# A change to a kernel

A Trainium2 kernel in raw Bass. Each change is traced through the code before it is run; then its result is given, and at the end why.

## The inputs

From the reference program:

~~~python
kernel_name = 'mk_hybrid_d1_jaxref_r4_1b2991'
~~~

The reference program's inputs, by name, type and shape:

~~~text
L0_attn_a_x: float32 [2, 1024, 1024]
L0_attn_a_w_attn: float32 [3072, 1024]
L0_attn_a_w_proj: float32 [1024, 1024]
L0_attn_a_adapter_wte: float32 [10, 1024]
L0_attn_a_gating: float32 [1]
L0_attn_b_Wqk_w: float32 [256, 1024]
L0_attn_b_Wqk_b: float32 [256]
L0_attn_b_Wv_w: float32 [128, 1024]
L0_attn_b_Wv_b: float32 [128]
L0_attn_b_Wo_w: float32 [1024, 128]
L0_attn_b_Wo_b: float32 [1024]
L0_ffn_W_base: float32 [1024, 1024]
L0_ffn_b_base: float32 [1024]
L0_ffn_W_router: float32 [8, 1024]
L0_ffn_b_router: float32 [8]
L0_ffn_lora_A: float32 [8, 1024, 16]
L0_ffn_lora_B: float32 [8, 16, 1024]
~~~

## The kernel

This version passes the check below. Parts that the changes do not touch are left out, as marked.

~~~python
from contextlib import ExitStack
import concourse.bass as bass
from concourse import mybir
F32 = mybir.dt.float32
F32R = mybir.dt.float32r
BF16 = mybir.dt.bfloat16
ALU = mybir.AluOpType
ACT = mybir.ActivationFunctionType
AX = mybir.AxisListType
P = 128
B = 2
T = 1024
C = 1024
TT = T // P
CC = C // P
HALF = 512
NH, HD = 32, 32
G = NH * HD // P
AK = 10
NE, R = 8, 16
NHB, HDB = 8, 16
GB = NHB // 4
EPS = 1e-5
MASKED = -1e30
SCALE_A = HD ** -0.5
SCALE_ADAPTER = C ** -0.5
SCALE_B_OUT = (NHB * HDB) ** -0.5
# ... lines 28 to 34 stand in the diff
        if causal:
            order = ((0, 1), (1, 1), (7, 1), (0, 0), (2, 1), (6, 1), (3, 1), (2, 0), (5, 1), (4, 1), (1, 0), (3, 0))
# ... lines 37 to 53 left out
        self.last = [max(i for i, c in enumerate(self.main) if c[1] // HALF == h) for h in range(2)]
HA, HB = Heads(True), Heads(False)
def build_program(nc, x_in, w_qkv, w_proj, adapter, gating, rope_cos, rope_sin, w_base, b_base, w_lora_in,
                  b_router, w_lora_out, wb_qkv, bb_qkv, wb_out, bb_out, out):
    with ExitStack() as ctx:
        top = nc.sbuf_usable_end
        class Region:
            def __init__(self, start):
                self.at = start
            def __call__(self, name, shape, dtype):
                n = 2 if dtype == BF16 else 4
                for s in shape[1:]:
                    n *= s
                t = nc.alloc_sbuf_tensor_at(name, shape, dtype, offset=self.at)
                self.at += (n + 31) // 32 * 32
                assert self.at <= top, (name, self.at, top)
                return t
            def split(self, name, shape):
                return [self(f"{name}_{s}", shape, F32R) for s in ("hi", "lo")]
        def sem(name):
            return ctx.enter_context(nc.semaphore(name))
        def scratch(name, shape):
            return nc.dram_tensor(name, shape, F32, kind="Internal").ap()
        def raw(ap):
            return ap.bitcast(F32)
        keep = Region((nc.sbuf_base + 31) // 32 * 32)
        ident = keep("ident", [P, P], F32)
# ... lines 81 to 87 left out
        xt = keep.split("xt", [P, CC, T])
        dense = Region(keep.at)
        X = dense("X", [P, TT, C], F32)
        over_w = dense.at
        w = dense.split("w", [P, CC, HALF])
        w_raw = dense("w_raw", [P, CC, HALF], F32)
        lb = dense.split("lb", [P, C])
        lb_raw = dense("lb_raw", [P, C], F32)
        la = dense.split("la", [P, CC, P + NE])
        la_raw = dense("la_raw", [P, CC, P + NE], F32)
        h_sb = dense("h_sb", [P, T], F32)
        hw = dense.split("hw", [P, T])
        bias_row = dense("bias_row", [P, C], F32)
# ... lines 101 to 103 left out
        early = Region(over_w + 3 * CC * HALF * 4)
        at_raw = early("at_raw", [P, CC, AK], F32)
        at = early.split("at", [P, CC, AK])
# ... lines 107 to 113 stand in the diff
        rs = norm("rs", [P, 4, TT], F32)
        adp = Region(over_w)
        asc = adp("asc", [P, AH, T], F32)
        av = adp.split("av", [P, G, P])
        pa = adp.split("pa", [P, AH, T])
        a_e = adp("a_e", [P, 2, NH, AK], F32)
        a_s = adp("a_s", [P, 2, 4, NH], F32)
# ... lines 121 to 151 stand in the diff
        asc_dram = scratch("asc_dram", [B, G * 4 * AK, T])
        rd_dram = scratch("rd_dram", [B, G, 4, T])
        av_dram = [scratch(f"av_dram_{s}", [P, G, P]) for s in ("hi", "lo")]
        x_dram = scratch("x_dram", [B, P, TT, C])
# ... lines 156 to 159 left out
        c_in, at_in = sem("c_in"), sem("at_in")
        sw_in, sw_hi, sw_lo = sem("sw_in"), sem("sw_hi"), sem("sw_lo")
# ... lines 162 to 171 stand in the diff
                self.m_ready, self.mh_done = sem(f"{n}m_ready"), sem(f"{n}mh_done")
# ... lines 173 to 176 left out
                self.pv_done, self.y_tmp, self.y_done = sem(f"{n}pv_done"), sem(f"{n}y_tmp"), sem(f"{n}y_done")
                self.aux, self.w_in = sem(f"{n}aux"), sem(f"{n}w_in")
                self.w_hi, self.w_lo = sem(f"{n}w_hi"), sem(f"{n}w_lo")
                self.proj_done, self.raw_in = sem(f"{n}proj_done"), sem(f"{n}raw_in")
                self.src_hi, self.src_lo = sem(f"{n}src_hi"), sem(f"{n}src_lo")
# ... lines 182 to 184 left out
        SA, SB = AttentionSems("a_"), AttentionSems("b_")
        tab_in = sem("tab_in")
        turned, sin_done, cos_done, rope_done = sem("turned"), sem("sin_done"), sem("cos_done"), sem("rope_done")
# ... lines 188 to 197 left out
        class DenseSems:
            def __init__(self, n, parts):
                self.w_in = [sem(f"{n}w_in{i}") for i in range(parts)]
                self.w_hi, self.w_lo = sem(f"{n}w_hi"), sem(f"{n}w_lo")
# ... lines 202 to 214 stand in the diff
            settle(eng)
            eng.drain().then_inc(phase_done, 1)
            eng.wait_ge(phase_done, 5 * PHASES * b + 5 * (ph + 1))
            settle(eng)
# ... lines 219 to 289 stand in the diff
            if i == 0:
# ... lines 291 to 296 left out
        def pe_max(pe, H, S, b, g, v, first=False, last=False):
# ... lines 298 to 300 left out
            if i == 1 and not (first and v == 1):
# ... lines 302 to 304 left out
                pe.transpose(max_bank(n)[0:TT, 0:P], m_part[:, (j - 1) % 2, 0:TT], ident[:]).then_inc(S.max_ready, 1)
# ... lines 306 to 321 left out
        def dve_max(dve, H, S, b, g, v, first=False, last=False):
# ... lines 323 to 349 left out
        def sp_max_rows(sp, H, S, b, g, h, last=False):
# ... lines 351 to 354 left out
        def sp_stack(sp, H, S, b, g, h, first=False):
# ... lines 356 to 370 left out
        def pe_scores(pe, H, S, b, g, k, first=False):
# ... lines 372 to 385 left out
        def act_exp(act, H, S, b, g, k, ring, first=False):
# ... lines 387 to 393 left out
        def act_hi(act, H, S, b, g, k, ring, first=False):
# ... lines 395 to 406 left out
        def pe_pv(pe, H, S, b, g, k, ring, first=False):
# ... lines 408 to 431 left out
        def act_y(act, H, S, b, g, j, half, first=False):
# ... lines 433 to 452 left out
        Q_SLOTS, K_SLOTS, V_SLOTS = range(2, 10), range(11, 19), range(21, 29)
# ... lines 454 to 461 left out
        def pe_a_part(pe, b, g, p, first=False):
# ... lines 463 to 477 left out
        def dve_a_adapter_keys(dve, b, g, first=False):
# ... lines 479 to 488 left out
        def act_a_values(act, b, g, part, first=False):
# ... lines 490 to 501 left out
        def act_a_copy_out(act, b, g, p, first=False):
# ... lines 503 to 514 left out
            elif p == 1:
                act.wait_ge(SA.src_lo, 2 * G * b + 2 * g + 1)
                act.copy(turn[:], AUX).then_inc(SA.raw_in, 1)
            else:
                act.wait_ge(SA.src_lo, 2 * G * b + 2 * g + 2)
                act.copy(turn[0:4 * AK, :], AUX[0:4 * AK, :]).then_inc(asc_in, 1)
        def act_a_rope_hi(act, b, g, p):
            act.wait_ge(rope_done, 2 * G * b + 2 * g + p + 1)
            act.wait_ge(SA.stk_in[3], 96 * (G * b + g))
            act.copy(src[p][0][:], turn[:]).then_inc(SA.src_hi, 1)
        def dve_a_rope(dve, b, g, p):
            n = 2 * G * b + 2 * g + p
            dve.wait_ge(SA.raw_in, n + 1)
            dve.wait_ge(rope_done, n)
            settle(dve)
# ... lines 530 to 544 stand in the diff
            settle(sp)
            sp.dma_start(wq_raw[:], w_qkv[g, p]).then_inc(SA.w_in, 16)
        def pool_a_weights(pool, b, g, p, first=False):
            n = 3 * G * b + 3 * g + p
            pool.wait_ge(SA.w_in, 16 * n + 16)
# ... lines 550 to 552 left out
            pool.tensor_copy(wq[p][0][:], wq_raw[:]).then_inc(SA.w_hi, 1)
            pool.wait_ge(SA.w_hi, n + 1)
            pool.tensor_tensor(wq[p][1][:], wq_raw[:], raw(wq[p][0][:]), ALU.subtract).then_inc(SA.w_lo, 1)
# ... lines 556 to 584 left out
        def sp_a_adapter_store(sp, b, g):
            sp.wait_ge(asc_in, G * b + g + 1)
            settle(sp)
            sp.dma_start(asc_dram[b, bass.ts(g, 4 * AK), :], turn[0:4 * AK, :]).then_inc(asc_out, 16)
        def pe_a_group(pe, b, g, first, more):
            parts = []
# ... lines 591 to 660 left out
        def pool_a_group(pool, b, g, first, more):
            if not first:
# ... lines 663 to 669 stand in the diff
        def sp_a_group(sp, b, g, first, more):
# ... lines 671 to 685 left out
        def groups(eng, b, body):
            body(eng, b, 0, True, G - 1)
            with eng.Fori(1, G - 2) as g:
                body(eng, b, g, False, 2)
# ... lines 690 to 703 stand in the diff
            sp_a_result_store(sp, b, G - 1)
            sp.wait_ge(yt_out, 16 * (G * b + G))
            settle(sp)
            sp.wait_ge(asc_out, 16 * (G * b + G))
        def pool_a(pool, b):
            pool.memset(raw(kst[96:98, :, :]), 1.0).then_inc(SA.fill, 1)
            pool.wait_ge(SA.fill, 2 * b + 1)
            settle(pool)
# ... lines 712 to 725 stand in the diff
                    mm = pe.matmul(o, a, x, start=start, stop=stop)
# ... lines 727 to 749 left out
        def dve_a(dve, b):
# ... lines 751 to 756 stand in the diff
            for v in range(HA.lead):
# ... lines 758 to 762 left out
        CH_ROWS = [min(3, G - 3 * c) * 4 * AK for c in range(AH)]
        def sp_adapter(sp, b):
# ... lines 765 to 767 left out
            for s in range(2):
                sp.dma_start(raw(av[s][:]), av_dram[s]).then_inc(av_in, 16)
# ... lines 770 to 774 left out
        def pe_adapter(pe, b):
# ... lines 776 to 796 left out
            for g in range(G):
                c, rows = g // 3, CH_ROWS[g // 3]
# ... lines 799 to 843 left out
        def dve_adapter_lo(dve, b, t):
            dve.wait_ge(ad_phi, TT * b + t + 1)
            for (bank, lo), (_, hi) in zip(adapter_views(t, 1), adapter_views(t, 0)):
                last = dve.tensor_tensor(lo, bank, raw(hi), ALU.subtract)
            last.then_inc(ad_plo, 1)
        def act_adapter(act, b):
            for t in range(TT):
# ... lines 851 to 855 left out
                for bank, hi in adapter_views(t, 0):
                    last = act.copy(hi, bank)
                last.then_inc(ad_phi, 1)
            for g in range(G):
                act.wait_ge(ad_y, G * b + g + 1)
                act.copy(xt[0][:, g, :], y_sum[:, g % 2, :]).then_inc(ad_hi, 1)
        def pool_adapter(pool, b):
            for g in range(G):
                pool.wait_ge(ad_hi, G * b + g + 1)
                pool.tensor_tensor(xt[1][:, g, :], y_sum[:, g % 2, :], raw(xt[0][:, g, :]),
                                   ALU.subtract).then_inc(ad_lo, 1)
        class Dense:
            def __init__(self, name, b, f=0):
                self.ffn = name == "ffn"
                self.wide = name != "wo"
                self.S = SD if self.wide else SO
                self.cc = CC if self.wide else 1
# ... lines 873 to 949 stand in the diff
            def done(ins):
# ... lines 951 to 978 left out
            done(dve.tensor_copy(spread.rearrange("p (e r) -> p e r", r=R),
                                 t0.unsqueeze(2).broadcast_to([P, TT * NE, R])))
# ... lines 981 to 1015 stand in the diff
                    for a, x in PRODUCTS:
                        for h in range(2):
                            mm = pe.matmul(banks[0:m, bank + h, :], la[a][:, c, rows], xt[x][:, c, h * HALF:(h + 1) * HALF],
# ... lines 1019 to 1026 left out
        def pe_turn_weights(pe, f):
# ... lines 1028 to 1030 left out
            for t in range(TT):
                mm = pe.transpose(AUX[:, t * P:(t + 1) * P], spread[:, t * P:(t + 1) * P], ident[:])
            mm.then_inc(f_wt, 1)
        def pe_dense(pe, b, d):
# ... lines 1035 to 1072 stand in the diff
                settle(sp)
                sp.dma_start(wq_raw[:], wb_qkv[p]).then_inc(SB.w_in, 16)
# ... lines 1075 to 1240 left out
        def dve_setup(dve):
# ... lines 1242 to 1250 left out
            for j in range(4):
                rows, cols = slice(32 * j, 32 * j + 32), slice(AK * j, AK * j + AK)
                dve.tensor_copy(ak_all[rows, :, 0, cols], turned_keys[rows]).then_inc(s_tr, 1)
            dve.wait_ge(s_tr, 5)
            for j in range(4):
                rows, cols = slice(32 * j, 32 * j + 32), slice(AK * j, AK * j + AK)
                dve.tensor_tensor(ak_all[rows, :, 1, cols], turned_keys[rows], raw(ak_all[rows, :, 0, cols]), ALU.subtract)
            dve.wait_ge(s_av, 1)
            dve.tensor_tensor(avs[1][:], akv[:, 1, :], raw(avs[0][:]), ALU.subtract).then_inc(s_av, 1)
        def pe_setup(pe):
# ... lines 1261 to 1271 left out
            for g in range(G):
                mm = pe.transpose(banks[:, 2, g * AK:(g + 1) * AK], akv[:, 0, g * P:(g + 1) * P], ident[0:AK, 0:AK])
# ... lines 1274 to 1310 stand in the diff
        @block.scalar
# ... lines 1312 to 1319 left out
def kernel(L0_attn_a_x, L0_attn_a_w_attn, L0_attn_a_w_proj, L0_attn_a_adapter_wte, L0_attn_a_gating,
# ... lines 1321 to 1337 left out
    arrays = {
# ... lines 1339 to 1343 left out
        "rope_cos": np.tile(np.concatenate([cos_t, cos_t]), (4, 1)),
        "rope_sin": np.tile(np.concatenate([-sin_t, sin_t]), (4, 1)),
# ... lines 1346 to 1364 left out
~~~

## The check

Each version is built for the chip and then run in the instruction-level simulator with its race detector on. The run must end, and the outputs must be finite and agree with the reference within bounds. A version can fail by a data race, a semaphore race, a deadlock, NaN or inf, wrong values, a read of memory that it has not written, or a refusal by the build. The simulator fills memory that was never written with NaN and refuses most reads of bytes that still belong to an earlier tile.

## Change 1, to the kernel above

~~~diff
--- before.py
+++ after.py
@@ -28,7 +28,7 @@
 LAG = 3
 RING = 4
 AH = 3
-PHASES = 11
+PHASES = 5
 PRODUCTS = ((0, 0), (0, 1), (1, 0))
 class Heads:
     def __init__(self, causal):
@@ -107,7 +107,7 @@
         akv = early("akv", [AK, 2, C], F32)
         avs = early.split("avs", [AK, C])
         zeros = early("zeros", [P, G * P], F32)
-        norm = Region(over_w)
+        norm = Region(dense.at)
         xn = norm("xn", [P, 2, C], F32)
         stats = norm("stats", [P, TT, 2, 6], F32)
         mv = norm("mv", [P, TT, 2], F32)
@@ -121,31 +121,34 @@
         yt_in_sb = adp("yt_in_sb", [P, 2, T], F32)
         y_sum = adp("y_sum", [P, 2, T], F32)
         att = Region(keep.at)
+        prob = att("prob", [P, 3, HALF], F32)
+        phl = att.split("prob", [P, 3, HALF])
+        y = att("y", [P, T], F32)
+        den = att("den", [P, T], F32)
+        y_tmp = att("y_tmp", [32, HALF], F32)
+        rot = att("rot", [P, T], F32)
+        over_tables = att.at
+        assert over_tables >= over_w
         cos = att("cos", [P, T], F32)
         sin = att("sin", [P, T], F32)
         wq = [att.split(f"wq{p}", [P, CC, P]) for p in range(3)]
         wq_raw = att("wq_raw", [P, CC, P], F32)
         qst = att("qst", [98, 4, T], F32R)
         kst = att("kst", [98, 4, T], F32R)
-        prob = att("prob", [P, 3, HALF], F32)
-        phl = att.split("prob", [P, 3, HALF])
         vst = att("vst", [P, TT, 4, 96], F32R)
-        src = [att.split(f"src{p}", [P, T]) for p in "qk"]
-        turn = att("turn", [P, T], F32)
-        rot = att("rot", [P, T], F32)
-        vt = att("vt", [P, T], F32)
-        y = att("y", [P, T], F32)
-        den = att("den", [P, T], F32)
-        rden = vt
-        y_tmp = att("y_tmp", [32, HALF], F32)
         ak_cur = att("ak_cur", [P, 2, 4 * AK], F32R)
         m_part = att("m_part", [P, 2, 16], F32)
         m_row = att.split("m_row", [TT, 2, P])
         d_col = att("d_col", [P, 32], F32)
         r_col = att("r_col", [P, 32], F32)
-        over = Region(keep.at)
+        assert att.at <= dense.at, "the layer norm's own tensors lie over projected rows only"
+        src = [att.split(f"src{p}", [P, T]) for p in "qk"]
+        turn = att("turn", [P, T], F32)
+        vt = att("vt", [P, T], F32)
+        rden = vt
+        over = Region(over_tables)
         vsb = over("vsb", [P, TT, NHB, 96], F32R)
-        assert over.at <= keep.at + 2 * T * 4 + 2 * CC * P * 4 + 2 * CC * P * 4, "vsb must end before wq2"
+        assert over.at <= over_tables + 2 * T * 4 + 4 * CC * P * 4, "vsb must end before wq2"
         banks = ctx.enter_context(nc.psum_tensor("banks", [P, 8, HALF], F32))
         AUX = banks[:, 0:2, :].rearrange("p b n -> p (b n)")
         yt_dram = scratch("yt_dram", [B, G, P, T])
@@ -162,10 +165,9 @@
         s_mm, s_ev, s_tr, s_av = sem("s_mm"), sem("s_ev"), sem("s_tr"), sem("s_av")
         s_zero, s_avd = sem("s_zero"), sem("s_avd")
         x_ld = [sem(f"x_ld{t}") for t in range(4)]
-        ln_dve, ln_root, ln_xn = sem("ln_dve"), sem("ln_root"), sem("ln_xn")
+        ln_stat, ln_scale, ln_root, ln_xn = sem("ln_stat"), sem("ln_scale"), sem("ln_root"), sem("ln_xn")
         ln_tr, ln_hi, ln_lo = sem("ln_tr"), sem("ln_hi"), sem("ln_lo")
-        x_sv = sem("x_sv")
-        LN_DVE = 8
+        LN_STAT, LN_SCALE = 3, 5
         class AttentionSems:
             def __init__(self, n):
                 self.max_ready, self.max_used = sem(f"{n}max_ready"), sem(f"{n}max_used")
@@ -202,13 +204,13 @@
                 self.tile, self.added = sem(f"{n}tile"), sem(f"{n}added")
         w_free = sem("w_free")
         SD, SO = DenseSems("d_", 4), DenseSems("o_", 1)
-        px_in, ox_in, o_bias = sem("px_in"), sem("ox_in"), sem("o_bias")
+        ox_in, o_bias = sem("ox_in"), sem("o_bias")
         f_in = [sem(f"f_in{i}") for i in range(3)]
         f_hi, f_lo, f_h, f_hsb, f_lg = sem("f_hi"), sem("f_lo"), sem("f_h"), sem("f_hsb"), sem("f_lg")
         f_zt, f_dve, f_wt, f_hw, f_hwhi, f_hwlo = (sem(n) for n in ("f_zt", "f_dve", "f_wt", "f_hw", "f_hwhi", "f_hwlo"))
         f_bias = sem("f_bias")
         F_DVE = 14
-        out_st = sem("out_st")
+        x_out = sem("x_out")
         def settle(eng):
             eng.sem_inc(passed, 1)
         def phase_end(eng, b, ph):
@@ -219,71 +221,82 @@
         def setup_end(eng):
             eng.drain().then_inc(setup_done, 1)
             eng.wait_ge(setup_done, 5)
-        def sp_norm(sp, b, n):
-            if n == 0:
-                for t in range(4):
-                    sp.dma_start(X[:, 2 * t:2 * t + 2, :],
-                                 x_in[b, 2 * t * P:2 * (t + 1) * P, :].rearrange("(t p) c -> p t c", p=P)).then_inc(x_ld[t], 16)
-            if n == 2:
-                sp.dma_start(x_dram[b], X[:]).then_inc(x_sv, 16)
-                sp.wait_ge(x_sv, 16 * b + 16)
-        def dve_norm(dve, b, n):
-            i = 4 * b + n
-            for t in range(TT):
-                if n == 0:
-                    dve.wait_ge(x_ld[t // 2], 16 * b + 16)
-                for h in range(2):
-                    last = dve.bn_stats(stats[:, t, h, :], X[:, t, h * HALF:(h + 1) * HALF])
-            last.then_inc(ln_dve, 1)
-            dve.wait_ge(ln_dve, LN_DVE * i + 1)
+        def dve_norm_statistics(dve, i, t):
+            n = LN_STAT * (TT * i + t)
+            for h in range(2):
+                last = dve.bn_stats(stats[:, t, h, :], X[:, t, h * HALF:(h + 1) * HALF])
+            last.then_inc(ln_stat, 1)
+            dve.wait_ge(ln_stat, n + 1)
             settle(dve)
-            for t in range(TT):
-                last = dve.bn_aggr(mv[:, t, :], stats[:, t, :, :].rearrange("p h s -> p (h s)"))
-            last.then_inc(ln_dve, 1)
-            dve.wait_ge(ln_dve, LN_DVE * i + 2)
-            var, root, inv, tmp = (rs[:, j, :] for j in range(4))
-            dve.tensor_scalar(var, mv[:, :, 1], EPS, None, ALU.add).then_inc(ln_dve, 1)
-            dve.wait_ge(ln_root, i + 1)
-            dve.reciprocal(inv, root).then_inc(ln_dve, 1)
-            dve.wait_ge(ln_dve, LN_DVE * i + 4)
-            dve.tensor_tensor(tmp, inv, inv, ALU.mult).then_inc(ln_dve, 1)
-            dve.wait_ge(ln_dve, LN_DVE * i + 5)
-            dve.tensor_tensor(tmp, tmp, var, ALU.mult).then_inc(ln_dve, 1)
-            dve.wait_ge(ln_dve, LN_DVE * i + 6)
-            dve.tensor_scalar(tmp, tmp, -0.5, 1.5, ALU.mult, ALU.add).then_inc(ln_dve, 1)
-            dve.wait_ge(ln_dve, LN_DVE * i + 7)
-            dve.tensor_tensor(inv, inv, tmp, ALU.mult).then_inc(ln_dve, 1)
-            dve.wait_ge(ln_dve, LN_DVE * i + 8)
-            for t in range(TT + 1):
+            dve.bn_aggr(mv[:, t, :], stats[:, t, :, :].rearrange("p h s -> p (h s)")).then_inc(ln_stat, 1)
+            dve.wait_ge(ln_stat, n + 2)
+            dve.tensor_scalar(rs[:, 0, t:t + 1], mv[:, t, 1:2], EPS, None, ALU.add).then_inc(ln_stat, 1)
+        def dve_norm_scale(dve, i, t):
+            n = LN_SCALE * (TT * i + t)
+            var, root, inv, tmp = (rs[:, j, t:t + 1] for j in range(4))
+            dve.wait_ge(ln_root, TT * i + t + 1)
+            dve.reciprocal(inv, root).then_inc(ln_scale, 1)
+            dve.wait_ge(ln_scale, n + 1)
+            dve.tensor_tensor(tmp, inv, inv, ALU.mult).then_inc(ln_scale, 1)
+            dve.wait_ge(ln_scale, n + 2)
+            dve.tensor_tensor(tmp, tmp, var, ALU.mult).then_inc(ln_scale, 1)
+            dve.wait_ge(ln_scale, n + 3)
+            dve.tensor_scalar(tmp, tmp, -0.5, 1.5, ALU.mult, ALU.add).then_inc(ln_scale, 1)
+            dve.wait_ge(ln_scale, n + 4)
+            dve.tensor_tensor(inv, inv, tmp, ALU.mult).then_inc(ln_scale, 1)
+            if t >= 2:
+                dve.wait_ge(ln_tr, TT * i + t - 1)
+            dve.wait_ge(ln_scale, n + 5)
+            dve.tensor_scalar(xn[:, t % 2, :], X[:, t, :], mv[:, t, 0:1], inv,
+                              ALU.subtract, ALU.mult).then_inc(ln_xn, 1)
+        def dve_norm_lo(dve, i, t):
+            dve.wait_ge(ln_hi, TT * i + t + 1)
+            dve.tensor_tensor(xt[1][:, :, t * P:(t + 1) * P], norm_bank(t),
+                              raw(xt[0][:, :, t * P:(t + 1) * P]), ALU.subtract).then_inc(ln_lo, 1)
+        def dve_norm_step(dve, i, t):
+            if t < TT:
+                dve_norm_statistics(dve, i, t)
+            if 1 <= t <= TT:
+                dve_norm_scale(dve, i, t - 1)
+            if t >= 2:
+                dve_norm_lo(dve, i, t - 2)
+        def act_norm_step(act, i, t):
+            if t < TT:
+                act.wait_ge(ln_stat, LN_STAT * (TT * i + t) + 3)
+                act.activation(rs[:, 1, t:t + 1], rs[:, 0, t:t + 1], ACT.Sqrt).then_inc(ln_root, 1)
+            if t >= 2:
+                s = t - 2
+                act.wait_ge(ln_tr, TT * i + s + 1)
+                act.copy(xt[0][:, :, s * P:(s + 1) * P], norm_bank(s)).then_inc(ln_hi, 1)
+        def pe_norm_step(pe, i, t):
+            if t < 2:
+                return
+            s = t - 2
+            pe.wait_ge(ln_xn, TT * i + s + 1)
+            if s >= 2:
+                pe.wait_ge(ln_lo, TT * i + s - 1)
+            for c in range(CC):
+                last = pe.transpose(norm_bank(s)[:, c, :], xn[:, s % 2, c * P:(c + 1) * P], ident[:])
+            last.then_inc(ln_tr, 1)
+        def norm_bank(t):
+            q = 2 * (t % 2)
+            return banks[:, q:q + 2, :].rearrange("p b (c t) -> p (b c) t", t=P)
+        def sp_norm(sp, b):
+            sp_load_x(sp, x_in[b].rearrange("(t p) c -> p t c", p=P))
+        def sp_load_x(sp, source):
+            for q in range(4):
+                sp.dma_start(X[:, 2 * q:2 * q + 2, :], source[:, 2 * q:2 * q + 2, :]).then_inc(x_ld[q], 16)
+        def dve_norm(dve, b):
+            for t in range(TT + 2):
                 if t < TT:
-                    if t >= 2:
-                        dve.wait_ge(ln_tr, TT * i + t - 1)
-                    dve.tensor_scalar(xn[:, t % 2, :], X[:, t, :], mv[:, t, 0:1], inv[:, t:t + 1],
-                                      ALU.subtract, ALU.mult).then_inc(ln_xn, 1)
-                if t >= 1:
-                    s = t - 1
-                    dve.wait_ge(ln_hi, TT * i + s + 1)
-                    dve.tensor_tensor(xt[1][:, :, s * P:(s + 1) * P], norm_bank(s),
-                                      raw(xt[0][:, :, s * P:(s + 1) * P]), ALU.subtract).then_inc(ln_lo, 1)
-        def norm_bank(t):
-            q = 2 * (t % 4)
-            return banks[:, q:q + 2, :].rearrange("p b (c t) -> p (b c) t", t=P)
-        def act_norm(act, b, n):
-            i = 4 * b + n
-            act.wait_ge(ln_dve, LN_DVE * i + 3)
-            act.activation(rs[:, 1, :], rs[:, 0, :], ACT.Sqrt).then_inc(ln_root, 1)
-            for t in range(TT):
-                act.wait_ge(ln_tr, TT * i + t + 1)
-                act.copy(xt[0][:, :, t * P:(t + 1) * P], norm_bank(t)).then_inc(ln_hi, 1)
-        def pe_norm(pe, b, n):
-            i = 4 * b + n
-            for t in range(TT):
-                pe.wait_ge(ln_xn, TT * i + t + 1)
-                if t >= 4:
-                    pe.wait_ge(ln_lo, TT * i + t - 3)
-                for c in range(CC):
-                    last = pe.transpose(norm_bank(t)[:, c, :], xn[:, t % 2, c * P:(c + 1) * P], ident[:])
-                last.then_inc(ln_tr, 1)
+                    dve.wait_ge(x_ld[t // 2], 16 * (3 * b + 1))
+                dve_norm_step(dve, 4 * b, t)
+        def act_norm(act, b):
+            for t in range(TT + 2):
+                act_norm_step(act, 4 * b, t)
+        def pe_norm(pe, b):
+            for t in range(TT + 2):
+                pe_norm_step(pe, 4 * b, t)
         def main_bank(k):
             return banks[:, 4 + k % 2, :]
         def max_index(H, j, i, first):
@@ -530,15 +543,15 @@
             dve.stream_shuffle(rot[:], turn[:], [(i + HD // 2) % HD for i in range(HD)]).then_inc(turned, 1)
             dve.wait_ge(turned, n + 1)
             dve.tensor_tensor(rot[:], rot[:], sin[:], ALU.mult).then_inc(sin_done, 1)
-        def pool_a_rope(pool, b, g, p):
+        def a_rope(eng, b, g, p):
             n = 2 * G * b + 2 * g + p
-            pool.wait_ge(turned, n + 1)
-            pool.tensor_tensor(turn[:], turn[:], cos[:], ALU.mult).then_inc(cos_done, 1)
-            pool.wait_ge(cos_done, n + 1)
-            pool.wait_ge(sin_done, n + 1)
-            pool.tensor_tensor(turn[:], turn[:], rot[:], ALU.add).then_inc(rope_done, 1)
-            pool.wait_ge(SA.src_hi, n + 1)
-            pool.tensor_tensor(src[p][1][:], turn[:], raw(src[p][0][:]), ALU.subtract).then_inc(SA.src_lo, 1)
+            eng.wait_ge(turned, n + 1)
+            eng.tensor_tensor(turn[:], turn[:], cos[:], ALU.mult).then_inc(cos_done, 1)
+            eng.wait_ge(cos_done, n + 1)
+            eng.wait_ge(sin_done, n + 1)
+            eng.tensor_tensor(turn[:], turn[:], rot[:], ALU.add).then_inc(rope_done, 1)
+            eng.wait_ge(SA.src_hi, n + 1)
+            eng.tensor_tensor(src[p][1][:], turn[:], raw(src[p][0][:]), ALU.subtract).then_inc(SA.src_lo, 1)
         def sp_a_weights(sp, b, g, p):
             n = 3 * G * b + 3 * g + p
             sp.wait_ge(SA.w_lo, n)
@@ -663,7 +676,7 @@
                 pool_a_result(pool, b, g - 1)
             for p in range(2):
                 if more:
-                    pool_a_rope(pool, b, g + 1, p)
+                    a_rope(pool, b, g + 1, p)
             for p in range(3):
                 if more >= 2:
                     pool_a_weights(pool, b, g + 2, p)
@@ -690,14 +703,16 @@
             body(eng, b, G - 2, False, 1)
             body(eng, b, G - 1, False, 0)
         def sp_a(sp, b):
-            sp.dma_start(cos[:], rope_cos).then_inc(tab_in, 16)
-            sp.dma_start(sin[:], rope_sin).then_inc(tab_in, 16)
-            for g in range(2):
-                for p in range(3):
-                    sp_a_weights(sp, b, g, p)
-            sp_a_adapter_store(sp, b, 0)
+            for p in range(3):
+                sp_a_weights(sp, b, 0, p)
+                if p == 0:
+                    sp.dma_start(cos[:], rope_cos).then_inc(tab_in, 16)
+                    sp.dma_start(sin[:], rope_sin).then_inc(tab_in, 16)
             for h in range(3):
                 sp_stack(sp, HA, SA, b, 0, h, first=True)
+            for p in range(3):
+                sp_a_weights(sp, b, 1, p)
+            sp_a_adapter_store(sp, b, 0)
             sp_max_rows(sp, HA, SA, b, 0, 0)
             groups(sp, b, sp_a_group)
             sp_a_result_denominators(sp, b, G - 1)
@@ -712,14 +727,12 @@
             pool.memset(raw(vst[:, :, :, 2 * HD:3 * HD]), 1.0).then_inc(SA.fill, 1)
             for p in range(3):
                 pool_a_weights(pool, b, 0, p, first=True)
-            pool.wait_ge(tab_in, 32 * b + 32)
-            for p in range(2):
-                pool_a_rope(pool, b, 0, p)
             for p in range(3):
                 pool_a_weights(pool, b, 1, p)
             groups(pool, b, pool_a_group)
             pool_a_result(pool, b, G - 1)
         def pe_a(pe, b):
+            pe.wait_ge(ln_lo, TT * (4 * b + 1))
             for p in range(3):
                 pe_a_part(pe, b, 0, p, first=True)
                 for o, a, x, start, stop in pe_project(p):
@@ -751,6 +764,7 @@
             dve.wait_ge(tab_in, 32 * b + 32)
             for p in range(2):
                 dve_a_rope(dve, b, 0, p)
+                a_rope(dve, b, 0, p)
             dve_a_adapter_keys(dve, b, 0)
             for part in range(2):
                 dve_a_values(dve, b, 0, part)
@@ -873,77 +887,107 @@
                 self.parts = 4 if self.wide else 1
                 self.loads = 2 if self.wide else 1
                 self.i = 3 * b + (0 if name == "proj" else 1 + f) if self.wide else b
-                self.f = 2 * b + f
+                self.f, self.f0 = 2 * b + f, f
                 self.dram = {"proj": w_proj, "ffn": w_base, "wo": wb_out}[name]
                 self.name = name
-                self.lag = LAG if self.ffn else 0
+                self.norm = {"proj": 4 * b + 1, "wo": 4 * b + 3, "ffn": 4 * b + 2 if f == 0 else None}[name]
+            def finished(self, i):
+                return (() if i < LAG else range(LAG + 1) if i == LAG else (i,)) if self.ffn else (i,)
             def chunks(self, part, s=None):
+                if not self.wide:
+                    return (h_sb if s is None else hw[s])[:].rearrange("p (o n) -> p o n", o=2)
                 t = w_raw if s is None else w[s]
                 return t[:, 2 * part:2 * part + 2, :]
             def weights(self, s, c, o):
-                return w[s][:, c, :] if self.wide else w[s][:, o, :]
+                return w[s][:, c, :] if self.wide else hw[s][:, o * HALF:(o + 1) * HALF]
+            def load_index(self, o):
+                return self.loads * self.i + o
+        def sp_dense_weights(sp, d, o, first=False):
+            for q in range(d.parts):
+                if not first:
+                    sp.wait_ge(d.S.w_lo, d.parts * (d.load_index(o) - 1) + q + 1)
+                    settle(sp)
+                src_ap = d.dram[o, :, 2 * q:2 * q + 2, :] if d.wide else d.dram
+                sp.dma_start(d.chunks(q), src_ap).then_inc(d.S.w_in[q], 16)
         def sp_dense(sp, b, d):
-            if d.ffn:
-                sp.dma_start(la_raw[:], w_lora_in).then_inc(f_in[0], 16)
-            for o in range(d.loads):
-                for q in range(d.parts):
-                    if o:
-                        sp.wait_ge(d.S.w_lo, d.parts * (d.loads * d.i + o - 1) + q + 1)
-                        settle(sp)
-                    src_ap = d.dram[o, :, 2 * q:2 * q + 2, :] if d.wide else d.dram
-                    sp.dma_start(d.chunks(q), src_ap).then_inc(d.S.w_in[q], 16)
-                if o == 0:
-                    if d.ffn:
-                        sp.dma_start(lb_raw[:], w_lora_out).then_inc(f_in[1], 16)
-                        sp.dma_start(bias_row[:], b_base.broadcast_to([P, C])).then_inc(f_in[2], 16)
-                    elif d.name == "proj":
-                        sp.dma_start(X[:], x_in[b].rearrange("(t p) c -> p t c", p=P)).then_inc(px_in, 16)
-                    else:
-                        sp.dma_start(X[:], x_dram[b]).then_inc(ox_in, 16)
-                        sp.dma_start(bias_row[:], bb_out.broadcast_to([P, C])).then_inc(ox_in, 16)
-        def sp_output(sp, b):
-            i = 3 * b + 2
-            for t in range(TT):
-                sp.wait_ge(SD.added, 2 * TT * i + TT + t + 1)
+            if d.name == "proj":
+                sp_dense_weights(sp, d, 0, first=True)
+                sp_load_x(sp, x_in[b].rearrange("(t p) c -> p t c", p=P))
+                sp_lora(sp)
+                sp.dma_start(bias_row[:], b_base.broadcast_to([P, C])).then_inc(f_in[2], 16)
+                sp_dense_weights(sp, d, 1)
+            elif d.name == "wo":
+                sp_dense_weights(sp, d, 0, first=True)
+                sp.dma_start(bias_row[:], bb_out.broadcast_to([P, C])).then_inc(ox_in, 16)
+                sp_load_x(sp, x_dram[b])
+                sp_lora(sp)
+                sp_dense_weights(sp, Dense("ffn", b, 1), 0)
+                sp.wait_ge(o_bias, TT * (b + 1))
                 settle(sp)
-                sp.dma_start(out[b, t * P:(t + 1) * P, :], X[:, t, :]).then_inc(out_st, 16)
-            sp.wait_ge(out_st, 16 * TT * (b + 1))
+                sp.dma_start(bias_row[:], b_base.broadcast_to([P, C])).then_inc(f_in[2], 16)
+            else:
+                if d.f0 == 0:
+                    sp_dense_weights(sp, d, 0)
+                sp_dense_weights(sp, d, 1)
+                for t in range(TT):
+                    sp.wait_ge(SD.added, 2 * TT * d.i + TT + t + 1)
+                    settle(sp)
+                    to = x_dram[b, :, t, :] if d.f0 == 0 else out[b, t * P:(t + 1) * P, :]
+                    sp.dma_start(to, X[:, t, :]).then_inc(x_out, 16)
+                sp.wait_ge(x_out, 16 * TT * (d.f + 1))
+        def sp_lora(sp):
+            sp.dma_start(la_raw[:], w_lora_in).then_inc(f_in[0], 16)
+            sp.dma_start(lb_raw[:], w_lora_out).then_inc(f_in[1], 16)
         def pool_dense(pool, b, d):
             if d.name == "proj":
                 return
             if d.ffn:
                 pool.wait_ge(f_in[2], 16 * d.f + 16)
             else:
-                pool.wait_ge(ox_in, 32 * b + 32)
+                pool.wait_ge(ox_in, 16 * b + 16)
             for t in range(TT):
+                if d.ffn:
+                    pool.wait_ge(ln_xn, TT * (4 * b + 1 + 2 * d.f0) + t + 1)
+                else:
+                    pool.wait_ge(x_ld[t // 2], 16 * (3 * b + 3))
                 pool.tensor_tensor(X[:, t, :], X[:, t, :], bias_row[:], ALU.add).then_inc(f_bias if d.ffn else o_bias, 1)
         def act_dense(act, b, d):
-            if d.ffn:
-                act.wait_ge(f_in[0], 16 * d.f + 16)
-                act.copy(la[0][:], la_raw[:]).then_inc(f_hi, 1)
-            act_dense_weights(act, d, 0)
-            if d.ffn:
-                act.wait_ge(f_in[1], 16 * d.f + 16)
-                act.copy(lb[0][:], lb_raw[:]).then_inc(f_hi, 1)
+            if d.name == "ffn":
+                if d.f0 == 0:
+                    act_dense_weights(act, d, 0)
                 act.wait_ge(f_h, d.f + 1)
                 act.activation(logit_t[:], banks[0:NE, 2:4, :].rearrange("p b n -> p (b n)"), ACT.Identity,
                                bias=b_rout[:, 0:1]).then_inc(f_lg, 1)
                 act.copy(h_sb[:], AUX).then_inc(f_hsb, 1)
                 act.wait_ge(f_hw, d.f + 1)
                 act.copy(hw[0][:], h_sb[:]).then_inc(f_hwhi, 1)
-            for o in range(1, d.loads):
-                act_dense_weights(act, d, o)
+                act_dense_weights(act, d, 1)
+            else:
+                act_dense_weights(act, d, 0)
+                f = 2 * b + (d.name == "wo")
+                for i, (hi, source) in enumerate(((la[0], la_raw), (lb[0], lb_raw))):
+                    act.wait_ge(f_in[i], 16 * f + 16)
+                    act.copy(hi[:], source[:]).then_inc(f_hi, 1)
+                if d.name == "wo":
+                    act_dense_weights(act, Dense("ffn", b, 1), 0)
+                else:
+                    act_dense_weights(act, d, 1)
+            if d.norm is not None:
+                for t in range(TT + 2):
+                    act_norm_step(act, d.norm, t)
         def act_dense_weights(act, d, o):
             for q in range(d.parts):
-                n = d.parts * (d.loads * d.i + o) + q
-                act.wait_ge(d.S.w_in[q], 16 * (d.loads * d.i + o) + 16)
-                if o:
-                    act.wait_ge(w_free, d.parts * d.i + q + 1)
+                at_load = d.load_index(o)
+                act.wait_ge(d.S.w_in[q], 16 * at_load + 16)
+                if d.wide and not (d.name == "proj" and o == 0):
+                    if q < d.parts - 1:
+                        act.wait_ge(w_free, (d.parts - 1) * (at_load - 1) + q + 1)
+                    else:
+                        act.wait_ge(SD.tile, TT * at_load)
                 act.copy(d.chunks(q, 0), d.chunks(q)).then_inc(d.S.w_hi, 1)
         def dve_dense_weights(dve, d, o, parts=None):
             for q in parts or range(d.parts):
-                n = d.parts * (d.loads * d.i + o) + q
-                dve.wait_ge(d.S.w_hi, n + 1)
+                dve.wait_ge(d.S.w_hi, d.parts * d.load_index(o) + q + 1)
                 dve.tensor_tensor(d.chunks(q, 1), d.chunks(q), raw(d.chunks(q, 0)), ALU.subtract).then_inc(d.S.w_lo, 1)
         def dve_routing(dve, f):
             step = [0]
@@ -981,35 +1025,49 @@
             assert step[0] == F_DVE, step[0]
         def dve_dense(dve, b, d):
             if d.ffn:
-                dve.wait_ge(f_hi, 2 * d.f + 1)
-                dve.tensor_tensor(la[1][:], la_raw[:], raw(la[0][:]), ALU.subtract).then_inc(f_lo, 1)
-            dve_dense_weights(dve, d, 0)
-            if d.ffn:
-                dve.wait_ge(f_hi, 2 * d.f + 2)
-                dve.tensor_tensor(lb[1][:], lb_raw[:], raw(lb[0][:]), ALU.subtract).then_inc(f_lo, 1)
+                if d.f0 == 0:
+                    dve_dense_weights(dve, d, 0)
                 dve_routing(dve, d.f)
                 dve.wait_ge(f_wt, d.f + 1)
                 dve.wait_ge(f_hsb, d.f + 1)
                 dve.tensor_tensor(h_sb[:], AUX, h_sb[:], ALU.mult).then_inc(f_hw, 1)
                 dve.wait_ge(f_hwhi, d.f + 1)
                 dve.tensor_tensor(hw[1][:], h_sb[:], raw(hw[0][:]), ALU.subtract).then_inc(f_hwlo, 1)
+            else:
+                dve_dense_weights(dve, d, 0)
             n = 2 * TT
-            for i in range(n + d.lag):
-                if d.loads == 2 and i in (TT - 1, TT):
-                    dve_dense_weights(dve, d, 1, range(d.parts - 1) if i < TT else (d.parts - 1,))
-                if i < d.lag:
-                    continue
-                o, t = divmod(i - d.lag, TT)
-                if i == d.lag:
-                    if d.name == "proj":
-                        dve.wait_ge(px_in, 16 * b + 16)
+            for i in range(n):
+                if i == TT - 2 and not d.ffn:
+                    f = 2 * b + (d.name == "wo")
+                    for j, (lo, hi, source) in enumerate(((la[1], la[0], la_raw), (lb[1], lb[0], lb_raw))):
+                        dve.wait_ge(f_hi, 2 * f + j + 1)
+                        dve.tensor_tensor(lo[:], source[:], raw(hi[:]), ALU.subtract).then_inc(f_lo, 1)
+                if i == TT - 1:
+                    if d.wide:
+                        dve_dense_weights(dve, d, 1, range(d.parts - 1))
                     else:
-                        dve.wait_ge(f_bias if d.ffn else o_bias, TT * (d.f + 1) if d.ffn else TT * (b + 1))
-                dve.wait_ge(d.S.tile, n * d.i + i - d.lag + 1)
-                x = X[:, t, o * HALF:(o + 1) * HALF]
-                dve.tensor_tensor(x, banks[:, 4 + (i - d.lag) % RING, :], x, ALU.add).then_inc(d.S.added, 1)
+                        dve_dense_weights(dve, Dense("ffn", b, 1), 0)
+                for m in d.finished(i):
+                    o, t = divmod(m, TT)
+                    if o == 0:
+                        if d.name == "proj":
+                            dve.wait_ge(x_ld[t // 2], 16 * (3 * b + 2))
+                        else:
+                            dve.wait_ge(f_bias if d.ffn else o_bias, TT * (d.f if d.ffn else b) + t + 1)
+                    dve.wait_ge(d.S.tile, n * d.i + m + 1)
+                    x = X[:, t, o * HALF:(o + 1) * HALF]
+                    dve.tensor_tensor(x, banks[:, 4 + m % RING, :], x, ALU.add).then_inc(d.S.added, 1)
+                    if i == TT - 1 and d.wide:
+                        dve_dense_weights(dve, d, 1, (d.parts - 1,))
+                if i >= TT and d.norm is not None:
+                    dve.wait_ge(d.S.added, n * d.i + i + 1)
+                    dve_norm_step(dve, d.norm, i - TT)
+            if d.norm is not None:
+                for t in (TT, TT + 1):
+                    dve_norm_step(dve, d.norm, t)
         def pe_lora_in(pe, f):
             pe.wait_ge(f_lo, 2 * f + 1)
+            pe.wait_ge(ln_lo, TT * (2 * f + 2))
             for bank, rows in ((2, slice(P, P + NE)), (0, slice(0, P))):
                 m = rows.stop - rows.start
                 for c in range(CC):
@@ -1035,38 +1093,40 @@
             if d.ffn:
                 pe_lora_in(pe, d.f)
             n = 2 * TT
-            for i in range(n + d.lag):
-                if i < n:
-                    o, t = divmod(i, TT)
-                    if i >= RING:
-                        pe.wait_ge(d.S.added, n * d.i + i - RING + 1)
-                    for q in range(d.parts):
-                        part = d.parts * (d.loads * d.i + min(o, d.loads - 1)) + q + 1
-                        if t == 0:
-                            pe.wait_ge(d.S.w_lo, part)
-                        for c in range(q * d.cc // d.parts, (q + 1) * d.cc // d.parts):
-                            for m, (x, a) in enumerate(PRODUCTS):
-                                mm = pe.matmul(banks[:, 4 + i % RING, :], xt[x][:, c, t * P:(t + 1) * P], d.weights(a, c, o),
-                                               start=c == 0 and m == 0, stop=not d.ffn and c == d.cc - 1 and m == 2)
-                                if i == TT and c == 0 and m == 0 and d.loads == 2:
-                                    mm.then_inc(w_free, 1)
-                        if i == TT - 1 and d.loads == 2 and q < d.parts - 1:
-                            mm.then_inc(w_free, 1)
-                    if not d.ffn:
-                        mm.then_inc(d.S.tile, 1)
+            for i in range(n):
+                o, t = divmod(i, TT)
+                if i >= RING:
+                    pe.wait_ge(d.S.added, n * d.i + i - RING + 1)
+                for q in range(d.parts):
+                    if t == 0:
+                        pe.wait_ge(d.S.w_lo, d.parts * d.load_index(min(o, d.loads - 1)) + q + 1)
+                    for c in range(q * d.cc // d.parts, (q + 1) * d.cc // d.parts):
+                        for m, (x, a) in enumerate(PRODUCTS):
+                            mm = pe.matmul(banks[:, 4 + i % RING, :], xt[x][:, c, t * P:(t + 1) * P], d.weights(a, c, o),
+                                           start=c == 0 and m == 0, stop=not d.ffn and c == d.cc - 1 and m == 2)
+                    if t == TT - 1 and q < d.parts - 1:
+                        mm.then_inc(w_free, 1)
+                if not d.ffn:
+                    mm.then_inc(d.S.tile, 1)
                 if d.ffn and i == 0:
                     pe_turn_logits(pe, d.f)
-                if d.ffn and i == d.lag - 1:
+                if d.ffn and i == LAG - 1:
                     pe_turn_weights(pe, d.f)
-                if d.ffn and i >= d.lag:
-                    o, t = divmod(i - d.lag, TT)
-                    if i == d.lag:
-                        pe.wait_ge(f_hwlo, d.f + 1)
-                        pe.wait_ge(f_lo, 2 * d.f + 2)
-                    for m, (x, a) in enumerate(PRODUCTS):
-                        mm = pe.matmul(banks[:, 4 + (i - d.lag) % RING, :], hw[x][:, t * P:(t + 1) * P],
-                                       lb[a][:, o * HALF:(o + 1) * HALF], start=False, stop=m == 2)
-                    mm.then_inc(d.S.tile, 1)
+                if d.ffn and i == LAG:
+                    pe.wait_ge(f_hwlo, d.f + 1)
+                    pe.wait_ge(f_lo, 2 * d.f + 2)
+                if d.ffn:
+                    for m_i in d.finished(i):
+                        o, t = divmod(m_i, TT)
+                        for m, (x, a) in enumerate(PRODUCTS):
+                            mm = pe.matmul(banks[:, 4 + m_i % RING, :], hw[x][:, t * P:(t + 1) * P],
+                                           lb[a][:, o * HALF:(o + 1) * HALF], start=False, stop=m == 2)
+                        mm.then_inc(d.S.tile, 1)
+                if i >= TT and d.norm is not None:
+                    pe_norm_step(pe, d.norm, i - TT)
+            if d.norm is not None:
+                for t in (TT, TT + 1):
+                    pe_norm_step(pe, d.norm, t)
         def sp_b(sp, b):
             for p in range(3):
                 sp.wait_ge(SB.w_lo, 3 * b + p)
@@ -1274,37 +1334,27 @@
             mm.then_inc(s_tr, 1)
         def nothing(eng, *_):
             pass
-        def program(eng, setup, norm_, attention_a, adapter_, dense_, attention_b, output=nothing):
+        def program(eng, setup, norm_, attention_a, adapter_, dense_, attention_b):
             setup(eng)
             setup_end(eng)
             with eng.Fori(0, B) as b:
-                norm_(eng, b, 0)
+                norm_(eng, b)
+                attention_a(eng, b)
                 phase_end(eng, b, 0)
-                attention_a(eng, b)
+                adapter_(eng, b)
                 phase_end(eng, b, 1)
-                adapter_(eng, b)
+                dense_(eng, b, Dense("proj", b))
+                dense_(eng, b, Dense("ffn", b, 0))
                 phase_end(eng, b, 2)
-                dense_(eng, b, Dense("proj", b))
+                attention_b(eng, b)
                 phase_end(eng, b, 3)
-                norm_(eng, b, 1)
+                dense_(eng, b, Dense("wo", b))
+                dense_(eng, b, Dense("ffn", b, 1))
                 phase_end(eng, b, 4)
-                dense_(eng, b, Dense("ffn", b, 0))
-                phase_end(eng, b, 5)
-                norm_(eng, b, 2)
-                phase_end(eng, b, 6)
-                attention_b(eng, b)
-                phase_end(eng, b, 7)
-                dense_(eng, b, Dense("wo", b))
-                phase_end(eng, b, 8)
-                norm_(eng, b, 3)
-                phase_end(eng, b, 9)
-                dense_(eng, b, Dense("ffn", b, 1))
-                output(eng, b)
-                phase_end(eng, b, 10)
         block = ctx.enter_context(nc.Block())
         @block.sync
         def _(sp):
-            program(sp, sp_setup, sp_norm, sp_a, sp_adapter, sp_dense, sp_b, sp_output)
+            program(sp, sp_setup, sp_norm, sp_a, sp_adapter, sp_dense, sp_b)
         @block.gpsimd
         def _(pool):
             program(pool, pool_setup, nothing, pool_a, pool_adapter, pool_dense, pool_b)
~~~

### Trace

1. The hunks, in diff order.
   - `PHASES` 11 → 5.
   - `norm` moves from `over_w` to `dense.at`.
   - `att` is reordered: prob, phl, y, den, y_tmp and rot first; src, turn and vt last; `vsb` moves to `over_tables`.
   - Semaphores: `ln_stat`/`ln_scale` replace `ln_dve`; `x_sv`, `px_in` and `out_st` go; `x_out` comes.
   - The norm becomes a three-stage step per tile over banks 0-3.
   - The rope of group 0 moves from Pool to DVE; `sp_a` and `pool_a` are reordered; `pe_a` gains a `ln_lo` wait.
   - `Dense`: `wo` weights move to h_sb/hw, weights are indexed by `load_index`, `w_free` is recounted, and norms are fused into the dense loops.
   - The program keeps five phase ends.

2. Layout. prob 6 KiB, phl 12, y 4, den 4, y_tmp 2 and rot 4 give exactly 32 KiB, the size of X, so `over_tables >= over_w` holds with equality. From there: cos and sin 8, wq 24, wq_raw 4, qst 16, kst 16, vst 12 KiB, then small tensors of about 2.7 KiB, near 83 KiB. The printed dense tensors from `over_w` are w 32, w_raw 16, lb 8, lb_raw 4, la with its raw 12.75, h_sb 4, hw 8 and bias_row 4 KiB, about 88.75 KiB, so `att.at <= dense.at` holds. `vsb` is 24 KiB against an allowance of 8 + 16 KiB: equal, so it passes. The printed high end is ident 0.5 + xt 64 + X 32 + 88.75 + norm about 8.6, near 194 KiB. Lines 81-87 and 101-103 add more and are left out, so the space total cannot be formed.

3. Can attention A start while the norm still runs? Before the rows are projected, SP writes wq_raw, cos and sin, and Pool writes kst, vst and wq; all lie above `over_w`, outside X, and below `dense.at`, outside xn. src, turn and vt may cross `dense.at`, but turn is filled from AUX only after `pe.wait_ge(ln_lo, TT * (4 * b + 1))` lets PE project. For b=0 that is 8, the last `lo`, after every transpose has read xn. rot lies over X, and DVE writes it after its own norm. No overlap in time is found.

4. Norm pipeline, i=0. DVE t=0: statistics raise `ln_stat` to 3, and ACT waits 3. t=1: statistics, then scale(0) on `ln_root` 1. t=2: statistics, scale(1), then lo(0), which needs `ln_hi` 1; ACT gives that after sqrt(2) and `ln_tr` 1; PE gives `ln_tr` 1 after `ln_xn` 1, already met. t=3: scale(2) overwrites xn slot 0 and waits `ln_tr` 1. PE s=2 reuses banks 0-1 after `ln_lo` 1. Steps 8 and 9 finish scale(7), lo(6) and lo(7). There is no cycle. Each dependent DVE operation waits for its producer, as needed because the Trainium skill says the Vector engine's drain does not make a same-engine read-after-write safe.

5. DVE rope. `a_rope(dve, b, 0, p)` blocks on `SA.src_hi`. ACT gives it in `act_a_rope_hi` after `rope_done`; its stack wait is 0 at b=0. ACT's p=1 copy already needs `src_lo` of p=0, so it must follow hi(0). Is there DVE work that ACT needs before hi(1)? ACT's p=3 copy needs `src_lo` 2, and the body of `act_a` is left out; nothing printed demands it. For cos_done, rope_done and src_lo, Pool's first increment follows `turned` 3, which DVE raises after its group-0 operations. It waits for rope_done 2 first, and the ACT copy behind raw_in 3 follows the earlier src_lo use. The counters do not mix. The tables are covered by `tab_in` 32.

6. `sp_a` order. The stacks of heads 0-2 now precede weights of group 1 and the adapter store. They need src from DVE and ACT, which need only group-0 weights and the tables, issued earlier. The store's `asc_in` comes from ACT after src_lo 2. The body of `sp_stack` is left out; the printed producers make no cycle.

7. Weight counts. Loads are proj 0, 1; ffn0 2, 3; ffn1 4, 5; next b 6. Each wide load raises `w_free` three times, at tile 7. ACT for load 1, q=0 waits 1; load 2, q=0 waits 3·1+1=4, the first chunk freed by load 1. The last chunk waits `SD.tile` 8·load: 8 for load 1, 16 for load 2, 32 for load 4, the latter met when ffn0 ended. `wo` adds none because `q < 0` is false. `SD.w_in[q]` waits 16·load+16, and SP reloads w_raw only after the preceding load's `w_lo`. `SO` has one part per b and matches.

8. DVE against ACT at proj i=7: parts 0-2 need w_free from PE tile 7, which needs added 4, already done. Tile 7 is then added, then part 3. Can la and lb at i=6 block? SP issued la_raw and lb_raw before any wait on load 0, and ACT copies them before load 1. For `wo`, they precede SP's `o_bias` wait. Closed.

9. LoRA groups. `finished`: nothing for i=0-2, tiles 0-3 at i=3, then one each to 15. Tiles 0-3 sit in four distinct banks, 4-7, and PE tile 4 waits added 1. DVE uses the same list. Both finish 16.

10. Fused norm. At i=8 in proj, DVE adds tile 8, completing row 0, waits `added` 9, and runs norm step 0. PE writes transposes to banks 0-3 while main tiles use 4-7. xt columns of tile s are overwritten by ACT only after PE's transpose of s, issued two tiles after the second-half matmul on s; the skill states that matmuls complete in program order. DVE step t wants PE step t, which follows matmul i, whose wait is four tiles back. In ffn0, banks 0-3 were last read before `f_hwlo`, which PE awaits at i=3. `pe_lora_in` waits `TT * (2 * f + 2)`: 16 for norm 1, 32 for norm 3, 48 for norm 5. All correct.

11. X and bias. x_ld gets three loads per b, waited at 16·(3b+1), (3b+2) and (3b+3). Pool adds the ffn bias to row t after `ln_xn` of that row, so norm reads are finished; DVE waits `f_bias` TT·f+t+1. bias_row is reloaded in `wo` after all o_bias. ffn0 stores each row to x_dram after its second-half add, and SP waits x_out 128 before the phase end; `wo` reads it back. For f=1 the wait is 256. Closed.

12. h_sb and hw in `wo`. SP writes h_sb after the phase barrier, ACT writes hw[0], DVE hw[1], and PE waits `SO.w_lo`. ffn1 overwrites h_sb after `f_h`, which PE raises behind all `wo` matmuls; those needed the DVE subtraction. hw follows through f_hw. Bytes and names agree: [P, 1024] viewed as two 512-column halves.

13. Phases: each engine calls phase_end with 0-4, and `5 * PHASES * b` steps by 25. The barriers remain where regions change: after A, after the adapter, around B, and at the end of b.

14. Weighing. No printed count disagrees. The riskiest new access is the overlap of attention A's loads with the norm, closed by `over_tables` equal to `over_w` and by PE's `ln_lo` wait. Residual risk lies in the unprinted SBUF lines and in the order inside `act_a`. A pass is forecast.

Verdict before the run: it passes the check (chance of passing: 77 in 100).

### Result

The version passed the check.

## Why change 1 passed

A near version deadlocked:

~~~text
DeadlockException: Deadlock detected!
simulate(): machine quiescent with 22 timeline(s) still parked — deadlock:
  Core 0: DVE waits for an instruction of its own.
  The program has branches, so an instruction said to be still to come may never run.
  Core 0: DVE is stuck at I-5762 (EventSemaphore, just before kernel.py:228): ln_dve (Sem119) is 4 and
~~~

From that version to this one (the hunks that bear on the fault; 11 others are left out):

~~~diff
--- before.py
+++ after.py
@@ -163,7 +166,7 @@
         s_zero, s_avd = sem("s_zero"), sem("s_avd")
         x_ld = [sem(f"x_ld{t}") for t in range(4)]
-        ln_dve, ln_root, ln_xn = sem("ln_dve"), sem("ln_root"), sem("ln_xn")
+        ln_stat, ln_scale, ln_root, ln_xn = sem("ln_stat"), sem("ln_scale"), sem("ln_root"), sem("ln_xn")
         ln_tr, ln_hi, ln_lo = sem("ln_tr"), sem("ln_hi"), sem("ln_lo")
-        LN_DVE = 8
+        LN_STAT, LN_SCALE = 3, 5
         class AttentionSems:
             def __init__(self, n):
@@ -220,29 +223,29 @@
             eng.wait_ge(setup_done, 5)
         def dve_norm_statistics(dve, i, t):
-            n = LN_DVE * (TT * i + t)
+            n = LN_STAT * (TT * i + t)
             for h in range(2):
                 last = dve.bn_stats(stats[:, t, h, :], X[:, t, h * HALF:(h + 1) * HALF])
-            last.then_inc(ln_dve, 1)
-            dve.wait_ge(ln_dve, n + 1)
+            last.then_inc(ln_stat, 1)
+            dve.wait_ge(ln_stat, n + 1)
             settle(dve)
-            dve.bn_aggr(mv[:, t, :], stats[:, t, :, :].rearrange("p h s -> p (h s)")).then_inc(ln_dve, 1)
-            dve.wait_ge(ln_dve, n + 2)
-            dve.tensor_scalar(rs[:, 0, t:t + 1], mv[:, t, 1:2], EPS, None, ALU.add).then_inc(ln_dve, 1)
+            dve.bn_aggr(mv[:, t, :], stats[:, t, :, :].rearrange("p h s -> p (h s)")).then_inc(ln_stat, 1)
+            dve.wait_ge(ln_stat, n + 2)
+            dve.tensor_scalar(rs[:, 0, t:t + 1], mv[:, t, 1:2], EPS, None, ALU.add).then_inc(ln_stat, 1)
         def dve_norm_scale(dve, i, t):
-            n = LN_DVE * (TT * i + t)
+            n = LN_SCALE * (TT * i + t)
             var, root, inv, tmp = (rs[:, j, t:t + 1] for j in range(4))
             dve.wait_ge(ln_root, TT * i + t + 1)
-            dve.reciprocal(inv, root).then_inc(ln_dve, 1)
-            dve.wait_ge(ln_dve, n + 4)
-            dve.tensor_tensor(tmp, inv, inv, ALU.mult).then_inc(ln_dve, 1)
-            dve.wait_ge(ln_dve, n + 5)
-            dve.tensor_tensor(tmp, tmp, var, ALU.mult).then_inc(ln_dve, 1)
-            dve.wait_ge(ln_dve, n + 6)
-            dve.tensor_scalar(tmp, tmp, -0.5, 1.5, ALU.mult, ALU.add).then_inc(ln_dve, 1)
-            dve.wait_ge(ln_dve, n + 7)
-            dve.tensor_tensor(inv, inv, tmp, ALU.mult).then_inc(ln_dve, 1)
+            dve.reciprocal(inv, root).then_inc(ln_scale, 1)
+            dve.wait_ge(ln_scale, n + 1)
+            dve.tensor_tensor(tmp, inv, inv, ALU.mult).then_inc(ln_scale, 1)
+            dve.wait_ge(ln_scale, n + 2)
+            dve.tensor_tensor(tmp, tmp, var, ALU.mult).then_inc(ln_scale, 1)
+            dve.wait_ge(ln_scale, n + 3)
+            dve.tensor_scalar(tmp, tmp, -0.5, 1.5, ALU.mult, ALU.add).then_inc(ln_scale, 1)
+            dve.wait_ge(ln_scale, n + 4)
+            dve.tensor_tensor(inv, inv, tmp, ALU.mult).then_inc(ln_scale, 1)
             if t >= 2:
                 dve.wait_ge(ln_tr, TT * i + t - 1)
-            dve.wait_ge(ln_dve, n + 8)
+            dve.wait_ge(ln_scale, n + 5)
             dve.tensor_scalar(xn[:, t % 2, :], X[:, t, :], mv[:, t, 0:1], inv,
                               ALU.subtract, ALU.mult).then_inc(ln_xn, 1)
@@ -260,5 +263,5 @@
         def act_norm_step(act, i, t):
             if t < TT:
-                act.wait_ge(ln_dve, LN_DVE * (TT * i + t) + 3)
+                act.wait_ge(ln_stat, LN_STAT * (TT * i + t) + 3)
                 act.activation(rs[:, 1, t:t + 1], rs[:, 0, t:t + 1], ACT.Sqrt).then_inc(ln_root, 1)
             if t >= 2:
~~~

The version could break most easily in the order that `dve_norm_step` sets: statistics of tile t run before the scale of tile t-1. Each wait must therefore count only increments that precede it in that order. `n = LN_STAT * (TT * i + t)` with three increments and `n = LN_SCALE * (TT * i + t)` with five, on two semaphores, do so. For i=0, statistics of tile 1 wait for 4 and 5 on `ln_stat`; scale of tile 0 waits for 1 to 5 on `ln_scale`.

The near version put all eight increments of a tile on one semaphore, `n = LN_DVE * (TT * i + t)`. Tile 0's statistics raised `ln_dve` to 3 and tile 1's `bn_stats` raised it to 4. The next line, `dve.wait_ge(ln_dve, n + 1)`, asks for 9. The five missing increments belong to the scale of tile 0, behind that wait on the same engine. The message agrees: "DVE waits for an instruction of its own", `ln_dve` "is 4". The printed message ends before the awaited value; 9 is counted from the code.

The kernel before the change also used `ln_dve`, but ran all of a norm's steps in program order, so each wait followed its increments. The deciding rule comes from the code: a threshold must be reachable by work not queued behind it.

On a chip. No chip run of this version is shown, and a pass in the simulator leaves that open.

The trace in hindsight. One figure of step 2 is false: the printed high end is not the norm region's, near 194 KiB. The attention region, with `src`, `turn` and `vt` (24 KiB) behind its first 32 + 82.7 KiB, ends near 203 KiB over the 64.5 KiB of ident and xt. The change only reorders that region, so its size does not grow, and the pass shows that it fits. Step 4 decided it: it ran the staggered order, found `ln_stat` at 3 after tile 0 and "no cycle". It did not recount the thresholds 4 and 5 of tile 1 or 1 to 5 on `ln_scale`, and step 14 named the table overlap as riskiest, while the near run failed over the counts. Recounted, the 32 KiB, 24 KiB, `w_free`, `ln_lo` and x_ld figures agree with the code.

Step 2's total, step 5's `act_a` order and step 6's `sp_stack` rested on left-out lines; the pass settles those for the checker.

To carry over. When a loop is software-pipelined so that one engine runs a later tile's first stage before an earlier tile's last stage, recount every cumulative threshold in the new issue order. One semaphore counting both stages cannot keep the per-tile offsets of the old issue order.
